# A change to a kernel

A Trainium2 kernel in Tile. Each change is traced through the code before it is run; then its result is given, and at the end why.

## The inputs

From the reference program:

~~~python
kernel_name = 'mk_macaron_d1_jaxref_r8_12f43a'
~~~

The reference program's inputs, by name, type and shape:

~~~text
L0_attn_x: float32 [8, 1024, 128]
L0_attn_w_q: float32 [128, 128]
L0_attn_w_k: float32 [128, 128]
L0_attn_w_v: float32 [128, 128]
L0_ffn_input_ids: int32 [2, 64]
L0_ffn_gate_w: float32 [16, 128]
L0_ffn_gate_b: float32 [16]
L0_ffn_w13: float32 [16, 128, 128]
L0_ffn_w2: float32 [16, 128, 64]
L0_ffn_w13_s: float32 [128, 128]
L0_ffn_w2_s: float32 [128, 64]
~~~

## The kernel

This version passes the check below. Parts that the changes do not touch are left out, as marked.

~~~python
import math
from contextlib import ExitStack
# ... lines 3 to 11 stand in the diff
PSUM = bass.MemoryType.PSUM
P = 128
TOPK = 4
ROUTE_SCALE = 2.5
LN_EPS = 1e-5
TAKEN = 3.0e38
PAD = -3.0e38
MASKED = -1.0e30
@with_exitstack
def kernel_body(
    ctx: ExitStack,
    tc: tile.TileContext,
    x: bass.AP,
    w_qkv: bass.AP,
    gate_w: bass.AP,
    gate_b: bass.AP,
    w_gate: bass.AP,
    w_up: bass.AP,
    w_sh: bass.AP,
# ... lines 31 to 36 stand in the diff
    B, S, D = x.shape
    E = gate_w.shape[1]
    I = w_sh_down.shape[0]
    NT = S // P
    GT = 4
    NG = NT // GT
    W = GT * P
    EI = E * I
    NP = EI // P
    SCALE = 1.0 / math.sqrt(D)
# ... lines 47 to 54 stand in the diff
    dram = ctx.enter_context(tc.tile_pool(name="dram", bufs=3, space=bass.MemoryType.DRAM))
    ps_all = ctx.enter_context(tc.tile_pool(name="ps_all", bufs=1, space=PSUM))
    psum = ps_all.tile([P, 8 * W], F32, name="psum")
    def bank(i, n=1):
        return psum[:, i * W : (i + n) * W]
    held = {n: set() for n in range(8)}
    by_age = [6, 7, 1, 2, 3, 4, 5]
    now = [-1]
    def other_bank():
        for n in by_age:
            free = not held[n] & {now[0] - 1, now[0], now[0] + 1} and now[0] >= 0
            if n > 5 or free:
                by_age.remove(n)
                by_age.append(n)
                return bank(n)
    def tiles_of(ap):
        return ap.rearrange("p (j q) -> p j q", q=P)
    ident = const.tile([P, P], F32, name="ident")
    make_identity(nc, ident)
    causal = const.tile([P, P], F32, name="causal")
    make_causal_mask(nc, causal, MASKED)
# ... lines 76 to 85 stand in the diff
        if g == 0:
            xs[b] = xpool.tile([P, NT, D], F32, tag="x", name=f"x{b}")
        tiles = slice(g * GT, (g + 1) * GT)
        nc.sync.dma_start(
            out=xs[b][:, tiles, :], in_=x[b].rearrange("(t p) d -> p t d", p=P)[:, tiles, :]
        )
    load_x(0, 0)
    SW = P // GT
    gw = const.tile([P, SW], F32, name="gw")
    nc.vector.memset(gw[:, E:], 0.0)
    nc.scalar.dma_start(out=gw[:, :E], in_=gate_w)
    gb = const.tile([P, E], F32, name="gb")
    nc.scalar.dma_start(out=gb, in_=gate_b.broadcast_to([P, E]))
    ws = const.tile([P, 2 * I], F32, name="ws")
# ... lines 100 to 102 left out
    for n in range(2):
        cols = slice(n * EI // 2, (n + 1) * EI // 2)
# ... lines 105 to 108 left out
    wd = const.tile([P, NP, D], F32, name="wd")
    nc.sync.dma_start(out=wd, in_=w_down.rearrange("(n p) d -> p n d", p=P))
    wsd = const.tile([P, 2, D], F32, name="wsd")
    for n in range(2):
        rows = slice(n * I, (n + 1) * I)
        nc.vector.memset(wsd[rows, 1 - n, :], 0.0)
        nc.sync.dma_start(out=wsd[rows, n, :], in_=w_sh_down)
    wqkv = const.tile([P, 3, D], F32, name="wqkv")
    cs = const.tile([P, 2, S], F32, name="cs")
    for n in range(19):
        nc.tensor.matmul(bank(2)[:, :P], ident, ident, start=True, stop=True)
    def stats(key, b, tiles):
# ... lines 121 to 137 stand in the diff
                xn[:, j, :], xs[b][:, t, :], mvs[key][:, t, 0:1], rstd[:, j : j + 1],
                ALU.subtract, ALU.mult,
            )
        return xn
    def transposed(key, g, xn, hT):
        pt = other_bank()
        for j in range(GT):
# ... lines 145 to 150 stand in the diff
            self.key = f"f{layer}_{b}"
        def norm_a(self):
            self.rstd = deviation(self.key, self.g)
        def norm_b(self):
            self.xn = normed(self.key, self.b, self.g, self.rstd)
        def turn(self):
            self.hT = ln.tile([P, W], F32, tag="hT", name=f"hT_{self.nm}")
            transposed(self.key, self.g, self.xn, self.hT)
        def route_a(self):
            lt = other_bank()[:, :P]
            for j in range(GT):
                nc.tensor.matmul(
# ... lines 163 to 169 stand in the diff
            nc.tensor.transpose(self.lg, self.lt, ident)
        def score(self):
            self.sc = small.tile([P, GT, E], F32, tag="sc", name=f"sc_{self.nm}")
            lg = self.lg.rearrange("p (j e) -> p j e", e=SW)[:, :, :E]
            nc.scalar.activation(self.sc, lg, AF.Exp, scale=-1.0)
# ... lines 175 to 181 stand in the diff
            self.m8 = small.tile([P, GT, 8], F32, tag="m8", name=f"m8_{self.nm}")
            for j in range(GT):
                nc.vector.max(self.m8[:, j, :], self.bi[:, j, :E])
            nc.vector.memset(self.m8[:, :, TOPK:], PAD)
        def top_b(self):
            self.rp = small.tile([P, GT, E + TOPK], F32, tag="rp", name=f"rp_{self.nm}")
            for j in range(GT):
                nc.vector.match_replace(
                    self.rp[:, j, :], self.m8[:, j, :], self.bi[:, j, :], TAKEN
                )
        def top_c(self):
# ... lines 193 to 199 stand in the diff
            nc.vector.scalar_tensor_tensor(
# ... lines 201 to 222 stand in the diff
            nc.tensor.matmul(
                bank(2 * (k % 2) + 1), wg[:, units], self.hT, start=True, stop=True
# ... lines 225 to 231 stand in the diff
            if self.n > 0 or k > 0:
                self.gate(k)
            nc.tensor.matmul(u_ps, wu[:, units], self.hT, start=True, stop=True)
            sg = work.tile([P, W], F32, tag="sg", name=f"sg_{nm}")
            nc.scalar.activation(sg, g_ps, AF.Silu)
            hid = self.hidT[:, k, :]
# ... lines 238 to 244 stand in the diff
            for j in tiles:
                nc.tensor.matmul(
                    self.y_of(j), self.hidT[:, k, j * P : (j + 1) * P], wd[:, k, :],
                    start=(k == 0 and self.n == 0 and j == tiles[0]),
                    stop=(k == NP - 1 and j == tiles[-1]),
                )
        def down_shared(self, tiles=range(GT)):
            for j in tiles:
                nc.tensor.matmul(
                    self.y_of(j), self.sh[:, j * P : (j + 1) * P], wsd[:, self.n % 2, :],
                    start=(self.n > 0 and j == tiles[0]), stop=False,
                )
        def add(self, tiles=range(GT), queue=nc.sync):
            n = 0 if tiles[0] == 0 else 1
            y = tiles_of(bank(n))[:, tiles[0] : tiles[-1] + 1, :]
            ts = slice(self.g * GT + tiles[0], self.g * GT + tiles[-1] + 1)
            xg = xs[self.b][:, ts, :]
            nc.vector.scalar_tensor_tensor(xg, y, 0.5, xg, ALU.mult, ALU.add)
            if self.layer == 1:
                queue.dma_start(
                    out=out[self.b].rearrange("(t p) d -> p t d", p=P)[:, ts, :], in_=xg
                )
    class Shared:
        def __init__(self, pair):
            self.pair = pair
# ... lines 270 to 284 stand in the diff
        def deviations(self):
            self.rstd = [deviation(self.key, g) for g in range(NG)]
            b = self.b
# ... lines 288 to 294 stand in the diff
            self.xn[g] = normed(self.key, self.b, g, self.rstd[g])
        def turn(self, g):
            transposed(self.key, g, self.xn[g], self.hT[:, g * W : (g + 1) * W])
        def project(self, w, g):
# ... lines 299 to 308 stand in the diff
            nc.gpsimd.tensor_tensor(other, other, cs[:, 1, cols], ALU.mult)
            nc.gpsimd.tensor_tensor(r[:, cols], r[:, cols], other, ALU.add)
        def values(self, g):
            pv = tiles_of(other_bank())
            for j in range(GT):
                t = g * GT + j
                nc.tensor.matmul(
                    pv[:, j, :], self.hT[:, t * P : (t + 1) * P], wqkv[:, 2, :],
                    start=True, stop=True,
                )
            nc.scalar.copy(self.v[:, g * GT : (g + 1) * GT, :], pv)
    class Query:
        def __init__(self, heads, i):
            self.h, self.i, self.b = heads, i, heads.b
            self.nm = f"{heads.b}_{i}"
        def scores(self, first):
            h, i = self.h, self.i
            width = self.width = (i + 1) * P
            s = self.s = bank(first, 2)
            for c in range(0, width, W):
                e = min(c + W, width)
                nc.tensor.matmul(
                    s[:, c:e], h.q[:, i * P : width], h.k[:, c:e], start=True, stop=True
# ... lines 332 to 342 stand in the diff
            )
        def turn(self, half):
            if half == 0:
                self.prT = att.tile([P, NT, P], F32, tag="prT", name=f"prT_{self.nm}")
                rl = self.h.rl[:, self.i : self.i + 1]
                nc.vector.reciprocal(rl, rl)
            k = half * GT
            n = min(GT, self.i + 1 - k)
            if n <= 0:
                return
            tp = tiles_of(other_bank())
            for j in range(n):
                nc.tensor.transpose(
                    tp[:, j, :], self.pr[:, (k + j) * P : (k + j + 1) * P], ident
                )
            if half == 0:
                nc.scalar.copy(self.prT[:, k : k + n, :], tp[:, :n, :])
            else:
                nc.vector.tensor_copy(self.prT[:, k : k + n, :], tp[:, :n, :])
        def attend(self):
            i = self.i
            o = other_bank()[:, :D]
            for j in range(i + 1):
                nc.tensor.matmul(
                    o, self.prT[:, j, :], self.h.v[:, j, :], start=(j == 0), stop=(j == i)
                )
            xt = xs[self.b][:, i, :]
            nc.vector.scalar_tensor_tensor(
# ... lines 371 to 392 stand in the diff
    hold((1,), (NPER - 1, "D0"), (NPER - 1, "D8"))
    for p in range(NPER):
        hold((0,), (p, "U1"), (p, "D8"))
# ... lines 396 to 455 stand in the diff
        if gr.layer == 1:
            for t in range(gr.g * GT, (gr.g + 1) * GT):
                assert done[gr.b, t] < when(p - 2, "U5")
        if p % 2 == 0:
            pair = Shared(groups[p : p + 2])
# ... lines 461 to 481 stand in the diff
    at(0, "D6", lambda: stats("f0_1", 1, range(GT, NT)))
    def load_attention():
        nc.sync.dma_start(out=wqkv, in_=w_qkv)
        nc.sync.dma_start(out=cs, in_=rope)
    def run(p, slot):
        now[0] = when(p, slot)
        for f in jobs.pop((p, slot), []):
            f()
    gr = groups[0]
    stats("f0_0", 0, range(GT))
    gr.norm_a()
    gr.norm_b()
    gr.turn()
    gr.route_a()
    gr.gate(0)
    gr.route_b()
    gr.score()
    gr.top_a()
# ... lines 500 to 506 stand in the diff
    for p, gr in enumerate(groups):
        run(p, "U0")
        for k in range(NP):
            gr.up(k)
            if p == 0 and k < 2:
                run(p, f"U{k + 1}")
                if k == 1:
                    gr.weigh(k)
            else:
                gr.weigh(k)
                run(p, f"U{k + 1}")
        if p == NPER - 1:
# ... lines 519 to 533 left out
        for slot in slots:
# ... lines 535 to 548 left out
):
    import numpy as np
    import concourse.bacc as bacc
    from concourse.bass_utils import run_bass_kernel_spmd
    x = np.asarray(L0_attn_x)
    B, S, D = x.shape
    E, I2, _ = L0_ffn_w13.shape
    I = I2 // 2
    def transposed(w):
        return np.ascontiguousarray(np.asarray(w).T)
    def halves(w):
        w = np.asarray(w)
        return np.concatenate([w[0::2], w[1::2]], axis=0)
    w_qkv = np.stack(
        [transposed(halves(L0_attn_w_q)), transposed(halves(L0_attn_w_k)), transposed(L0_attn_w_v)],
# ... lines 564 to 569 stand in the diff
    cos, sin = np.cos(angle), np.sin(angle)
    rope = np.stack(
        [np.concatenate([cos, cos], axis=0), np.concatenate([sin, -sin], axis=0)], axis=1
    )
    arrays = {
        "x": x,
        "w_qkv": w_qkv,
        "gate_w": transposed(L0_ffn_gate_w),
        "gate_b": np.asarray(L0_ffn_gate_b).reshape(1, E),
        "w_gate": transposed(w13[:, :I].reshape(E * I, D)),
        "w_up": transposed(w13[:, I:].reshape(E * I, D)),
        "w_sh": transposed(L0_ffn_w13_s),
# ... lines 582 to 587 stand in the diff
    args = [
        nc.dram_tensor(name, a.shape, mybir.dt.from_np(a.dtype), kind="ExternalInput").ap()
        for name, a in arrays.items()
    ]
    args.append(nc.dram_tensor("out_x", x.shape, F32, kind="ExternalOutput").ap())
    with tile.TileContext(nc) as tc:
        kernel_body(tc, *args)
    r = run_bass_kernel_spmd(nc, [arrays], core_ids=[0])
    return r.results[0]["out_x"]
~~~

## The check

Each version is built for the chip and then run in the instruction-level simulator with its race detector on. The run must end, and the outputs must be finite and agree with the reference within bounds. A version can fail by a data race, a semaphore race, a deadlock, NaN or inf, wrong values, a read of memory that it has not written, or a refusal by the build. The simulator fills memory that was never written with NaN and refuses most reads of bytes that still belong to an earlier tile. Tile gives a tile its slot at its first write; tiles of one tag take their slots in the order in which the code first writes them, while other ready work may be reordered; a deadlock over slots is found when the kernel is built. The race detector takes semaphore waits and drains, with what follows from them, as order. Queue order serves between TensorE's matmuls and transposes, except in the row-tile case below; on another engine it does not order a compute instruction's write after an earlier compute instruction's read, whatever the distance. It also counts as data races, when nothing orders them, two engines on one PSUM bank and 32-partition quadrant, reads included; two matmuls from different row tiles of one tiling mode into one bank and quadrant; and two Pool instructions in which different Q7 cores both read or both write the same 16 partitions, the cores being counted from each operand's start partition. A wait on an engine's compute instruction covers its earlier compute instructions. Most reads of SBUF or PSUM bytes last written under another tensor's name are refused, padding included.

## Change 1, to the kernel above

~~~diff
--- before.py
+++ after.py
@@ -3,9 +3,11 @@
 import concourse.bass as bass
 import concourse.tile as tile
 from concourse import mybir
-from concourse.masks import make_causal_mask, make_identity
+from concourse.ap import dram_disjoint_views
+from concourse.masks import make_causal_mask, make_identity, make_upper_triangular
 from concourse._compat import with_exitstack
 F32 = mybir.dt.float32
+I32 = mybir.dt.int32
 AF = mybir.ActivationFunctionType
 ALU = mybir.AluOpType
 AX = mybir.AxisListType
@@ -31,6 +33,7 @@
     w_down: bass.AP,
     w_sh_down: bass.AP,
     rope: bass.AP,
+    w_table: bass.AP,
     out: bass.AP,
 ):
     nc = tc.nc
@@ -47,8 +50,10 @@
     assert D == P and 2 * I == P and NG == 2 and B == 8
     const = ctx.enter_context(tc.tile_pool(name="const", bufs=1))
     xpool = ctx.enter_context(tc.tile_pool(name="xpool", bufs=5))
+    sort = ctx.enter_context(tc.tile_pool(name="sort", bufs=2))
+    store = ctx.enter_context(tc.tile_pool(name="store", bufs=1, space=bass.MemoryType.DRAM))
     ln = ctx.enter_context(tc.tile_pool(name="ln", bufs=2))
-    small = ctx.enter_context(tc.tile_pool(name="small", bufs=3))
+    small = ctx.enter_context(tc.tile_pool(name="small", bufs=2))
     work = ctx.enter_context(tc.tile_pool(name="work", bufs=3))
     big = ctx.enter_context(tc.tile_pool(name="big", bufs=2))
     att = ctx.enter_context(tc.tile_pool(name="att", bufs=2))
@@ -76,10 +81,34 @@
     neg_half = const.tile([P, GT], F32, name="neg_half")
     nc.gpsimd.memset(neg_half, -0.5)
     biased = []
-    for n in range(2):
+    for n in range(4):
         bi = const.tile([P, GT, E + TOPK], F32, name=f"biased{n}")
         nc.gpsimd.memset(bi[:, :, E:], PAD)
         biased.append(bi)
+    tri = const.tile([P, P], F32, name="tri")
+    make_upper_triangular(nc, tri, 1.0, diag=False)
+    ones = const.tile([P, P], F32, name="ones")
+    nc.gpsimd.memset(ones, 1.0)
+    CB = 2
+    CT = CB * NT
+    NS = CT * TOPK + E
+    counts_i = const.tile([P, CT], I32, name="counts_i")
+    nc.gpsimd.iota(counts_i, pattern=[[P, CT]], base=0, channel_multiplier=0)
+    number_i = const.tile([P, 1], I32, name="number_i")
+    nc.gpsimd.iota(number_i, pattern=[[0, 1]], base=0, channel_multiplier=1)
+    counts = const.tile([P, CT], F32, name="counts")
+    nc.gpsimd.tensor_copy(counts, counts_i)
+    number = const.tile([P, 1], F32, name="number")
+    nc.gpsimd.tensor_copy(number, number_i)
+    LEAD = 8
+    sums = []
+    for n in range(2):
+        sm = const.tile([P, LEAD + CT, E], F32, name=f"sums{n}")
+        nc.gpsimd.memset(sm[:, :LEAD, :], 0.0)
+        es = const.tile([P, LEAD + E], F32, name=f"esums{n}")
+        nc.gpsimd.memset(es[:, :LEAD], 0.0)
+        sums.append((sm, es))
+    zeros = sums[0][0][:, :LEAD, :].rearrange("p t e -> p (t e)")
     ctx.enter_context(tc.manual_schedule())
     xs, mvs = [None] * B, {}
     def load_x(b, g):
@@ -121,17 +150,17 @@
         if key not in mvs:
             mvs[key] = small.tile([P, NT, 2], F32, tag="mv", name=f"mv_{key}", bufs=16)
         for t in tiles:
-            st = small.tile([P, 6], F32, tag="st", name=f"st_{key}_{t}")
+            st = small.tile([P, 6], F32, tag="st", name=f"st_{key}_{t}", bufs=3)
             nc.vector.bn_stats(st, xs[b][:, t, :])
             nc.vector.bn_aggr(mvs[key][:, t, :], st)
     def deviation(key, g):
         tiles = slice(g * GT, (g + 1) * GT)
-        rstd = small.tile([P, GT], F32, tag="rstd", name=f"rs_{key}_{g}")
+        rstd = small.tile([P, GT], F32, tag="rstd", name=f"rs_{key}_{g}", bufs=6)
         nc.vector.tensor_scalar(rstd, mvs[key][:, tiles, 1], LN_EPS, None, ALU.add)
         nc.gpsimd.tensor_tensor(rstd, rstd, neg_half, ALU.pow)
         return rstd
-    def normed(key, b, g, rstd):
-        xn = ln.tile([P, GT, D], F32, tag=f"xn{key[0]}", name=f"xn_{key}_{g}")
+    def normed(key, b, g, rstd, tag="xn", bufs=3):
+        xn = ln.tile([P, GT, D], F32, tag=tag, name=f"xn_{key}_{g}", bufs=bufs)
         for j in range(GT):
             t = g * GT + j
             nc.vector.tensor_scalar(
@@ -145,6 +174,7 @@
             nc.tensor.transpose(tiles_of(pt)[:, j, :], xn[:, j, :], ident)
         nc.scalar.copy(hT, pt)
     class Group:
+        chunk = None
         def __init__(self, layer, b, g, n):
             self.layer, self.b, self.g, self.n = layer, b, g, n
             self.nm = f"{layer}_{b}_{g}"
@@ -163,7 +193,7 @@
                     lt[j * SW : (j + 1) * SW, :], gw, self.hT[:, j * P : (j + 1) * P],
                     start=True, stop=True, tile_position=(0, j * SW),
                 )
-            self.lt = small.tile([P, P], F32, tag="lt", name=f"lt_{self.nm}", bufs=2)
+            self.lt = small.tile([P, P], F32, tag="lt", name=f"lt_{self.nm}", bufs=1)
             nc.scalar.copy(self.lt, lt)
         def route_b(self):
             self.lg = other_bank()[:, :P]
@@ -175,7 +205,7 @@
         def top_a(self):
             nc.vector.tensor_scalar(self.sc, self.sc, 1.0, None, ALU.add)
             nc.vector.reciprocal(self.sc, self.sc)
-            self.bi = biased[self.n % 2]
+            self.bi = biased[self.n % 2 + (2 if self.chunk else 0)]
             nc.vector.tensor_tensor(
                 self.bi[:, :, :E], self.sc, gb.unsqueeze(1).broadcast_to([P, GT, E]), ALU.add
             )
@@ -193,7 +223,7 @@
             sel = small.tile([P, GT, E], F32, tag="sel", name=f"sel_{self.nm}")
             nc.vector.tensor_tensor(sel, self.rp[:, :, :E], self.bi[:, :, :E], ALU.not_equal)
             nc.vector.tensor_tensor(sel, sel, self.sc, ALU.mult)
-            tot = small.tile([P, GT], F32, tag="tot", name=f"tot_{self.nm}")
+            tot = small.tile([P, GT], F32, tag="tot", name=f"tot_{self.nm}", bufs=3)
             nc.vector.tensor_reduce(tot, sel, AX.X, ALU.add)
             nc.vector.reciprocal(tot, tot)
             self.comb = small.tile([P, E, GT], F32, tag="comb", name=f"comb_{self.nm}")
@@ -201,22 +231,27 @@
                 self.comb.rearrange("p e t -> p t e"), sel, ROUTE_SCALE,
                 tot.unsqueeze(2).broadcast_to([P, GT, E]), ALU.mult, ALU.mult,
             )
-        def spread(self, parts=2):
+        def spread(self):
             n = E * GT
             ct = other_bank()[:, :P]
             nc.tensor.transpose(ct[:n, :], self.comb.rearrange("p e t -> p (e t)"), ident)
-            cT = small.tile([P, P], F32, tag="cT", name=f"cT_{self.nm}", bufs=2)
+            cT = small.tile([P, P], F32, tag="cT", name=f"cT_{self.nm}", bufs=1)
             nc.scalar.copy(cT[:n, :], ct[:n, :])
             cd = dram.tile([E, W], F32, tag="cd", name=f"cd_{self.nm}")
             nc.sync.dma_start(out=cd.rearrange("e (t p) -> (e t) p", p=P), in_=cT[:n, :])
-            pairs = cd.rearrange("(n h) s -> h n s", h=2)
-            self.cb = big.tile([P, NP, W], F32, tag="cb", name=f"cb_{self.nm}")
+            self.pairs = cd.rearrange("(n h) s -> h n s", h=2)
+            self.cb = [None] * 2
+        def load_weights(self, half, parts=1):
+            N = NP // 2
+            cb = big.tile([P, N, W], F32, tag="cb", name=f"cb_{self.nm}_{half}")
+            self.cb[half] = cb
             for q in range(parts):
-                ns = slice(q * NP // parts, (q + 1) * NP // parts)
+                ns = slice(q * N // parts, (q + 1) * N // parts)
+                src = slice(half * N + ns.start, half * N + ns.stop)
                 for h in range(2):
                     nc.sync.dma_start(
-                        out=self.cb[h * I : (h + 1) * I, ns, :],
-                        in_=pairs[h, ns, :].unsqueeze(0).broadcast_to([I, NP // parts, W]),
+                        out=cb[h * I : (h + 1) * I, ns, :],
+                        in_=self.pairs[h, src, :].unsqueeze(0).broadcast_to([I, N // parts, W]),
                     )
         def gate(self, k):
             units = slice(k * P, (k + 1) * P)
@@ -225,7 +260,7 @@
             )
         def up(self, k):
             if k == 0:
-                self.hidT = big.tile([P, NP, W], F32, tag="hidT", name=f"hidT_{self.nm}")
+                self.hidT = big.tile([P, NP, W], F32, tag="hidT", name=f"hidT_{self.nm}", bufs=1)
             nm = f"{self.nm}_{k}"
             units = slice(k * P, (k + 1) * P)
             g_ps, u_ps = bank(2 * (k % 2) + 1), bank(2 * (k % 2))
@@ -238,7 +273,9 @@
             nc.vector.tensor_tensor(hid, u_ps, sg, ALU.mult)
         def weigh(self, k):
             hid = self.hidT[:, k, :]
-            nc.gpsimd.tensor_tensor(hid, hid, self.cb[:, k, :], ALU.mult)
+            cb = self.cb[2 * k // NP][:, k % (NP // 2), :]
+            engine = nc.vector if self.n >= NPER - 4 and k % 2 else nc.gpsimd
+            engine.tensor_tensor(hid, hid, cb, ALU.mult)
         def y_of(self, j):
             return bank(0 if self.n < NPER - 1 or j < GT // 2 else 1)[:, j * P : (j + 1) * P]
         def down(self, k, tiles=range(GT)):
@@ -270,15 +307,242 @@
         def up(self):
             self.h = work.tile([P, W], F32, tag="sh", name=f"sh_{self.pair[0].nm}", bufs=1)
             for n, gr in enumerate(self.pair):
-                nc.tensor.matmul(bank(5 - n), ws, gr.hT, start=True, stop=True)
-            for n, gr in enumerate(self.pair):
-                s_ps = bank(5 - n)
+                s_ps = other_bank()
+                nc.tensor.matmul(s_ps, ws, gr.hT, start=True, stop=True)
                 ss = work.tile([P, W], F32, tag="sg", name=f"ss_{gr.nm}")
                 nc.scalar.activation(ss[I:, :], s_ps[:I, :], AF.Silu)
                 nc.vector.tensor_tensor(
                     self.h[n * I : (n + 1) * I, :], s_ps[I:, :], ss[I:, :], ALU.mult
                 )
                 gr.sh = self.h
+    class SortedGroup(Group):
+        def __init__(self, layer, b, g, n, chunk):
+            super().__init__(layer, b, g, n)
+            self.chunk = chunk
+            self.tiles = slice(n * GT, (n + 1) * GT)
+        def norm_b(self):
+            self.xn = normed(self.key, self.b, self.g, self.rstd, "xnc", CB * NG + 2)
+        def turn(self):
+            self.hT = ln.tile([P, W], F32, tag="hTs", name=f"hT_{self.nm}", bufs=3)
+            transposed(self.key, self.g, self.xn, self.hT)
+        def top_c(self):
+            chosen = self.chunk.chosen[:, self.tiles, :]
+            nc.vector.tensor_tensor(chosen, self.rp[:, :, :E], self.bi[:, :, :E], ALU.not_equal)
+            sel = small.tile([P, GT, E], F32, tag="sel", name=f"sel_{self.nm}")
+            nc.vector.tensor_tensor(sel, chosen, self.sc, ALU.mult)
+            tot = small.tile([P, GT], F32, tag="tot", name=f"tot_{self.nm}", bufs=3)
+            nc.vector.tensor_reduce(tot, sel, AX.X, ALU.add)
+            nc.vector.reciprocal(tot, tot)
+            nc.vector.scalar_tensor_tensor(
+                self.chunk.comb[:, self.tiles, :], sel, 0.5 * ROUTE_SCALE,
+                tot.unsqueeze(2).broadcast_to([P, GT, E]), ALU.mult, ALU.mult,
+            )
+        def shared_up(self):
+            p = other_bank()
+            nc.tensor.matmul(p, ws, self.hT, start=True, stop=True)
+            ss = work.tile([P, W], F32, tag="sg", name=f"ss_{self.nm}")
+            nc.scalar.activation(ss[I:, :], p[:I, :], AF.Silu)
+            self.h = work.tile([P, W], F32, tag="hs", name=f"sh_{self.nm}", bufs=2)
+            nc.vector.tensor_tensor(self.h[:I, :], p[I:, :], ss[I:, :], ALU.mult)
+        def shared(self):
+            y = other_bank()
+            for j in range(GT):
+                cols = slice(j * P, (j + 1) * P)
+                nc.tensor.matmul(
+                    y[:, cols], self.h[:I, cols], wsd[:I, 0, :], start=True, stop=True
+                )
+            tiles = slice(self.g * GT, (self.g + 1) * GT)
+            xg = xs[self.b][:, tiles, :]
+            nc.vector.scalar_tensor_tensor(xg, tiles_of(y), 0.5, xg, ALU.mult, ALU.add)
+            self.kept = dram.tile([P, GT, D], F32, tag="kept", name=f"kept_{self.nm}", bufs=8)
+            nc.sync.dma_start(out=self.kept, in_=xg)
+        def fetch(self):
+            self.x = sort.tile([P, GT, D], F32, tag="xr", name=f"xr_{self.nm}", bufs=1)
+            nc.sync.dma_start(out=self.x, in_=self.kept)
+        def gather(self, j, k):
+            if k == 0:
+                self.got = sort.tile([P, TOPK, D], F32, tag="got", name=f"got_{self.nm}_{j}")
+            t = self.n * GT + j
+            nc.gpsimd.indirect_dma_start(
+                out=self.got[:, k, :], out_offset=None, in_=self.chunk.results,
+                in_offset=bass.IndirectOffsetOnAxis(ap=self.chunk.place[:, t, k : k + 1], axis=0),
+            )
+        def gathered(self, j):
+            t = self.n * GT + j
+            xt = self.x[:, j, :]
+            for k in range(TOPK):
+                nc.vector.scalar_tensor_tensor(
+                    xt, self.got[:, k, :], self.chunk.weight[:, t, k : k + 1], xt,
+                    ALU.mult, ALU.add,
+                )
+            if j == GT - 1:
+                tiles = slice(self.g * GT, (self.g + 1) * GT)
+                nc.sync.dma_start(
+                    out=out[self.b].rearrange("(t p) d -> p t d", p=P)[:, tiles, :], in_=self.x
+                )
+    class Chunk:
+        def __init__(self, n, layer, batches):
+            self.n = n
+            self.groups = [
+                SortedGroup(layer, b, g, NG * m + g, self)
+                for m, b in enumerate(batches) for g in range(NG)
+            ]
+            self.rows = store.tile([NS * P, D], F32, name=f"rows{n}")
+            self.views = dram_disjoint_views(self.rows, CT * TOPK)
+            self.results = store.tile([NS * P, D], F32, name=f"results{n}")
+        def clear(self, part, parts):
+            n = NS * P // parts
+            nc.sync.dma_start(
+                out=self.rows[part * n : (part + 1) * n, :].rearrange("(p a) d -> p a d", p=P),
+                in_=zeros.unsqueeze(1).broadcast_to([P, n // P, D]),
+            )
+        def begin(self):
+            n = self.n
+            self.chosen = sort.tile([P, CT, E], F32, tag="chosen", name=f"chosen{n}", bufs=1)
+            self.comb = sort.tile([P, CT, E], F32, tag="combc", name=f"combc{n}", bufs=1)
+        def sums_of(self, k, steps, first):
+            for m, d in enumerate(steps):
+                a, b = sums[m % 2][k], sums[(m + 1) % 2][k]
+                n = a.shape[1] - LEAD
+                nc.vector.tensor_tensor(
+                    b[:, LEAD:], a[:, LEAD:], a[:, LEAD - d : LEAD - d + n], ALU.add
+                )
+            return sums[len(steps) % 2][k]
+        def count(self):
+            flat = self.chosen.rearrange("p t e -> p (t e)")
+            pk = other_bank()
+            n = CT * E
+            nc.tensor.matmul(pk[:, :n], ones, flat, start=True, stop=True)
+            nc.tensor.matmul(pk[:, n : 2 * n], tri, flat, start=True, stop=True)
+            nc.vector.tensor_copy(
+                sums[0][0][:, LEAD:, :], pk[:, :n].rearrange("p (t e) -> p t e", e=E)
+            )
+            at = self.at = sort.tile([P, CT, E], F32, tag="at", name=f"at{self.n}", bufs=1)
+            run_ = self.sums_of(0, (1, 2, 4, 8), None)
+            nc.vector.tensor_tensor(
+                at, pk[:, n : 2 * n].rearrange("p (t e) -> p t e", e=E),
+                run_[:, LEAD - 1 : LEAD - 1 + CT, :], ALU.add,
+            )
+            tot = run_[:, LEAD + CT - 1, :]
+            above = work.tile([P, E, CT], F32, tag="sg", name=f"above{self.n}")
+            nc.vector.tensor_tensor(
+                above, tot.unsqueeze(2).broadcast_to([P, E, CT]),
+                counts.unsqueeze(1).broadcast_to([P, E, CT]), ALU.is_gt,
+            )
+            nc.vector.tensor_reduce(sums[0][1][:, LEAD:], above, AX.X, ALU.add)
+            ends = self.ends = self.sums_of(1, (1, 2, 4, 8), None)
+            base = small.tile([P, E], F32, tag="base", name=f"base{self.n}", bufs=1)
+            nc.vector.tensor_scalar(
+                base, ends[:, LEAD - 1 : LEAD - 1 + E], float(P), 1.0, ALU.mult, ALU.add
+            )
+            upto = small.tile([P, E], F32, tag="upto", name=f"upto{self.n}", bufs=1)
+            nc.vector.tensor_scalar(upto, ends[:, LEAD:], number, None, ALU.is_le)
+            owner = small.tile([P, 1], F32, tag="owner", name=f"owner{self.n}", bufs=1)
+            nc.vector.tensor_reduce(owner, upto, AX.X, ALU.add)
+            self.owners = small.tile([P, SW], F32, tag="owners", name=f"ows{self.n}", bufs=1)
+            nc.vector.tensor_scalar(
+                self.owners, owner.broadcast_to([P, SW]), E - 1.0, None, ALU.min
+            )
+            nc.vector.tensor_tensor(
+                at, at, base.unsqueeze(1).broadcast_to([P, CT, E]), ALU.add
+            )
+            nc.vector.tensor_tensor(at, at, self.chosen, ALU.mult)
+        def places(self):
+            self.top = sort.tile([P, CT, 8], F32, tag="top8", name=f"top8_{self.n}")
+            for t in range(CT):
+                nc.vector.max(self.top[:, t, :], self.at[:, t, :])
+            self.place = sort.tile([P, CT, TOPK], I32, tag="place", name=f"place{self.n}")
+            nc.vector.tensor_scalar(
+                self.place, self.top[:, :, :TOPK], -1.0, None, ALU.add
+            )
+            op = other_bank()[:SW, :P]
+            nc.tensor.matmul(op, self.owners, ident, start=True, stop=True)
+            self.owner = sort.tile([1, P], I32, tag="owner", name=f"owner_i{self.n}")
+            nc.vector.tensor_scalar(self.owner, op[:1, :], float(D), None, ALU.mult)
+        def weights(self, m):
+            if m == 0:
+                self.weight = sort.tile([P, CT, TOPK], F32, tag="wk", name=f"wk{self.n}")
+            tiles = slice(m * GT, (m + 1) * GT)
+            eq = work.tile([P, GT, TOPK, E], F32, tag="sg", name=f"eq{self.n}_{m}")
+            shape = [P, GT, TOPK, E]
+            nc.vector.tensor_tensor(
+                eq, self.at[:, tiles, :].unsqueeze(2).broadcast_to(shape),
+                self.top[:, tiles, :TOPK].unsqueeze(3).broadcast_to(shape), ALU.is_equal,
+            )
+            nc.vector.tensor_tensor(
+                eq, eq, self.comb[:, tiles, :].unsqueeze(2).broadcast_to(shape), ALU.mult
+            )
+            nc.vector.tensor_reduce(self.weight[:, tiles, :], eq, AX.X, ALU.add)
+        def scatter(self, t, k):
+            nc.gpsimd.indirect_dma_start(
+                out=self.views[t * TOPK + k],
+                out_offset=bass.IndirectOffsetOnAxis(ap=self.place[:, t, k : k + 1], axis=0),
+                in_=self.groups[t // GT].xn[:, t % GT, :], in_offset=None,
+            )
+    class Rows:
+        def __init__(self, chunk, i):
+            self.chunk, self.i, self.nm = chunk, i, f"{chunk.n}_{i}"
+        def load(self):
+            self.x, self.w = [], []
+            for h in range(2):
+                q = 2 * self.i + h
+                x = sort.tile([P, GT, D], F32, tag="xs", name=f"xs{self.nm}_{h}")
+                nc.sync.dma_start(
+                    out=x,
+                    in_=self.chunk.rows[q * W : (q + 1) * W, :].rearrange("(t p) d -> p t d", p=P),
+                )
+                w = sort.tile([P, GT, 2 * D], F32, tag="wt", name=f"wt{self.nm}_{h}", bufs=4)
+                _, rows = nc.values_load_multi_w_load_instructions(
+                    self.chunk.owner[0:1, q * GT : (q + 1) * GT], engines=[mybir.EngineType.SP],
+                    min_val=0, max_val=(E - 1) * D,
+                    skip_runtime_bounds_check_because="the owner is held below the number of experts",
+                )
+                for j, row in enumerate(rows):
+                    nc.sync.dma_start(out=w[:, j, :], in_=w_table[bass.ds(row, D), :])
+                self.x.append(x)
+                self.w.append(w)
+        def turn(self):
+            self.hT = []
+            for h in range(2):
+                hT = ln.tile([P, W], F32, tag="hTs", name=f"hTs{self.nm}_{h}", bufs=3)
+                pt = other_bank()
+                for j in range(GT):
+                    nc.tensor.transpose(tiles_of(pt)[:, j, :], self.x[h][:, j, :], ident)
+                (nc.scalar.copy, nc.vector.tensor_copy)[h](hT, pt)
+                self.hT.append(hT)
+        def up(self):
+            self.h = work.tile([P, W], F32, tag="hs", name=f"hs{self.nm}", bufs=2)
+            for h in range(2):
+                p = other_bank()
+                for j in range(GT):
+                    cols = slice(j * P, (j + 1) * P)
+                    nc.tensor.matmul(
+                        p[:, cols], self.w[h][:, j, :D], self.hT[h][:, cols], start=True, stop=True
+                    )
+                ss = work.tile([P, W], F32, tag="sg", name=f"sq{self.nm}_{h}")
+                nc.scalar.activation(ss[I:, :], p[:I, :], AF.Silu)
+                nc.vector.tensor_tensor(
+                    self.h[h * I : (h + 1) * I, :], p[I:, :], ss[I:, :], ALU.mult
+                )
+        def down(self):
+            ps = [other_bank(), other_bank()]
+            for j in range(GT):
+                for h in range(2):
+                    rows, cols = slice(h * I, (h + 1) * I), slice(j * P, (j + 1) * P)
+                    nc.tensor.matmul(
+                        ps[h][:, cols], self.h[rows, cols], self.w[h][rows, j, D:],
+                        start=True, stop=True, tile_position=(h * I, 0),
+                    )
+            for h in range(2):
+                q = 2 * self.i + h
+                y = sort.tile([P, GT, D], F32, tag="ysb", name=f"ysb{self.nm}_{h}", bufs=2)
+                (nc.scalar.copy, nc.vector.tensor_copy)[h](y, tiles_of(ps[h]))
+                nc.sync.dma_start(
+                    out=self.chunk.results[q * W : (q + 1) * W, :].rearrange(
+                        "(t p) d -> p t d", p=P
+                    ),
+                    in_=y,
+                )
     class Heads:
         def __init__(self, b):
             self.b, self.key = b, f"a{b}"
@@ -288,7 +552,7 @@
             self.q = att.tile([P, S], F32, tag="q", name=f"q_{b}")
             self.k = att.tile([P, S], F32, tag="k", name=f"k_{b}")
             self.v = att.tile([P, NT, D], F32, tag="v", name=f"v_{b}")
-            self.rl = small.tile([P, NT], F32, tag="rl", name=f"rl_{b}")
+            self.rl = small.tile([P, NT], F32, tag="rl", name=f"rl_{b}", bufs=3)
             self.hT = ln.tile([P, S], F32, tag="hTa", name=f"hT_{self.key}", bufs=1)
             self.xn = [None] * NG
         def norm(self, g):
@@ -299,10 +563,10 @@
             nm = f"{'qk'[w]}_{self.b}_{g}"
             r = (self.q, self.k)[w]
             cols = slice(g * W, (g + 1) * W)
-            p = bank(5 - w)
+            p = other_bank()
             nc.tensor.matmul(p, wqkv[:, w, :], self.hT[:, cols], start=True, stop=True)
             H = D // 2
-            other = work.tile([P, W], F32, tag="ot", name=f"o_{nm}", bufs=2)
+            other = work.tile([P, W], F32, tag="sg", name=f"o_{nm}")
             nc.scalar.copy(other[:H, :], p[H:, :])
             nc.scalar.copy(other[H:, :], p[:H, :])
             nc.vector.tensor_tensor(r[:, cols], p, cs[:, 0, cols], ALU.mult)
@@ -332,11 +596,11 @@
                 )
             diag = s[:, i * P : width]
             nc.vector.tensor_tensor(diag, diag, causal, ALU.add)
-            top = self.top = small.tile([P, 1], F32, tag="top", name=f"top_{self.nm}")
+            top = self.top = small.tile([P, 1], F32, tag="top", name=f"top_{self.nm}", bufs=4)
             nc.vector.tensor_reduce(top, s[:, :width], AX.X, ALU.max)
             nc.vector.tensor_scalar(top, top, -SCALE, None, ALU.mult)
         def exp(self):
-            self.pr = att.tile([P, S], F32, tag="pr", name=f"pr_{self.nm}", bufs=3)
+            self.pr = att.tile([P, S], F32, tag="pr", name=f"pr_{self.nm}")
             nc.scalar.activation(
                 self.pr[:, : self.width], self.s[:, : self.width], AF.Exp, bias=self.top,
                 scale=SCALE, accum_out=self.h.rl[:, self.i : self.i + 1],
@@ -371,22 +635,24 @@
                 xt, o, self.h.rl[:, i : i + 1], xt, ALU.mult, ALU.add
             )
             stats(f"f1_{self.b}", self.b, [i])
-    LAG = 4
-    order = [(0, b) for b in range(LAG)]
-    for b in range(LAG, B):
-        order += [(1, b - LAG), (0, b)]
-    order += [(1, b) for b in range(B - LAG, B)]
+    SCATTER = (58, 50)
+    GATHER = ((18 * 16 + 11, 50), (18 * 19 + 8, 58))
+    SORTED = 2 * CB
+    order = [(0, b) for b in range(B)] + [(1, b) for b in range(SORTED, B)]
     NPER = NG * len(order)
     groups = [
         Group(layer, b, g, 2 * n + g) for n, (layer, b) in enumerate(order) for g in range(NG)
     ]
     heads = [Heads(b) for b in range(B)]
+    chunks = [Chunk(n, 1, range(n * CB, (n + 1) * CB)) for n in range(SORTED // CB)]
     jobs = {}
     def at(p, slot, *fs):
         jobs.setdefault((p, slot), []).extend(fs)
     slots = [f"U{k}" for k in range(NP + 1)] + [f"D{k}" for k in range(NP + 1)]
     def when(p, slot):
         return p * len(slots) + slots.index(slot)
+    def place_of(n):
+        return n // len(slots), slots[n % len(slots)]
     def hold(banks, first, last):
         for n in banks:
             held[n] |= set(range(when(*first), when(*last) + 1))
@@ -396,60 +662,49 @@
         hold((1,), (p, "U1"), (p, "U8"))
         hold((2, 3), (p, "U1"), (p, "D1"))
     turn_of = {(gr.layer, gr.b, gr.g): p for p, gr in enumerate(groups)}
-    queue = [(b, i) for b in range(B) for i in range(NT)]
     starts, done = {}, {}
-    for p in range(3, 29):
-        for n in range(2 if p in (15, 21) or (p % 2 == 0 and p != 26) else 3):
-            if not queue:
-                continue
-            b, i = queue.pop(0)
-            starts.setdefault(b, p)
-            q = Query(heads[b], i)
-            s, first, e, t0, t1, a = (
-                ((p, "U7"), 4, (p, "D0"), (p, "D3"), (p, "D5"), (p, "D7")),
-                ((p, "D2"), 2, (p, "D5"), (p, "D8"), (p + 1, "U0"), (p + 1, "U2")),
-                ((p, "D4"), 4, (p, "D7"), (p + 1, "U3"), (p + 1, "U4"), (p + 1, "U5")),
-            )[n]
-            at(*s, lambda q=q, first=first: q.scores(first))
-            hold((first, first + 1), s, e)
-            at(*e, q.exp)
-            at(*t0, lambda q=q: q.turn(0))
-            at(*t1, lambda q=q: q.turn(1))
-            at(*a, q.attend)
-            done[b, i] = when(*a)
-    assert not queue
+    for n in range(B * NT):
+        b, i, p = n // NT, n % NT, 3 + n // 4
+        starts.setdefault(b, p)
+        q = Query(heads[b], i)
+        s, first, e, t0, t1, a = (
+            ((p, "U2"), 4, (p, "U4"), (p, "U6"), (p, "U7"), (p, "D0")),
+            ((p, "U6"), 4, (p, "U8"), (p, "D2"), (p, "D3"), (p, "D5")),
+            ((p, "D2"), 2, (p, "D4"), (p, "D7"), (p, "D8"), (p + 1, "U1")),
+            ((p, "D5"), 4, (p, "D7"), (p + 1, "U2"), (p + 1, "U3"), (p + 1, "U5")),
+        )[n % 4]
+        at(*s, lambda q=q, first=first: q.scores(first))
+        hold((first, first + 1), s, e)
+        at(*e, q.exp)
+        at(*t0, lambda q=q: q.turn(0))
+        at(*t1, lambda q=q: q.turn(1))
+        at(*a, q.attend)
+        done[b, i] = when(*a)
     for b in range(B):
         h, st = heads[b], starts[b]
-        ready = when(turn_of[0, b, 1] + 1, "U7")
-        if b == 0:
-            p0, p1 = st - 1, st - 1
-            places = ("U8", "D0", "D2", "D3", "D5", "D6", "D7", "D8")
-        else:
-            p0, p1 = st - 2, st - 1
-            places = ("D0", "D3", "D5", "D8", "U1", "U4", "U5", "U6")
-        assert ready < when(p0, places[0])
-        at(p0, places[0], h.deviations)
-        at(p0, places[1], lambda h=h: h.norm(0))
-        at(p0, places[2], lambda h=h: h.norm(1))
-        at(p0, places[3], lambda h=h: h.turn(0))
-        at(p1, places[4], lambda h=h: h.turn(1))
+        p = st - 1
+        assert when(turn_of[0, b, 1] + 1, "U7") < when(p, "U8")
+        at(p, "U8", h.deviations)
+        at(p, "D0", lambda h=h: h.norm(0))
+        at(p, "D2", lambda h=h: h.norm(1))
+        at(p, "D3", lambda h=h: h.turn(0))
+        at(p, "D5", lambda h=h: h.turn(1))
         for w in range(2):
-            for p, slot, g in ((p1, places[5 + w], 0), (st, ("U4", "U5")[w], 1)):
-                at(p, slot, lambda h=h, w=w, g=g: h.project(w, g))
-                hold((5 - w,), (p, slot), (p, slot))
-        at(p1, places[7], lambda h=h: h.values(0))
+            at(p, ("D6", "D7")[w], lambda h=h, w=w: h.project(w, 0))
+            at(st, ("U4", "U5")[w], lambda h=h, w=w: h.project(w, 1))
+        at(p, "D8", lambda h=h: h.values(0))
         at(st, "U6", lambda h=h: h.values(1))
     for p, gr in enumerate(groups):
         steps = (
             gr.norm_a, gr.norm_b, gr.turn, gr.route_a, gr.route_b, gr.score, gr.top_a, gr.top_b,
-            gr.top_c, gr.spread,
+            gr.top_c, gr.spread, lambda gr=gr: gr.load_weights(0), lambda gr=gr: gr.load_weights(1),
         )
         if p == 1:
             steps = steps[1:]
-            places = [(0, s) for s in ("U3", "U5", "U6", "U8", "D0", "D1", "D2", "D3", "D6")]
+            places = [(0, s) for s in ("U3", "U5", "U6", "U8", "D0", "D1", "D2", "D3", "D4", "D5", "D6")]
         else:
             places = [(p - 2, s) for s in ("U5", "D1", "D4", "D5", "D7", "D7", "D8", "D8")]
-            places += [(p - 1, "U1"), (p - 1, "U3")]
+            places += [(p - 1, "U1"), (p - 1, "U3"), (p - 1, "U6"), (p - 1, "D3")]
         if p > 0:
             for f, place in zip(steps, places):
                 at(*place, f)
@@ -461,21 +716,67 @@
             if p == 0:
                 at(0, "D0", pair.up)
                 at(0, "D3", gr.down_shared)
-                hold((4, 5), (0, "D0"), (0, "D1"))
             else:
                 jobs[p, "U0"] = [pair.up] + jobs.get((p, "U0"), [])
-                hold((4, 5), (p, "U0"), (p, "U1"))
         if gr.layer == 0:
             t = gr.g * GT
             for s in ("U5", "U7"):
                 at(p + 1, s, lambda b=gr.b, t=t: stats(f"a{b}", b, (t, t + 1)))
                 t += 2
+    PER = len(slots)
+    for c, chunk in enumerate(chunks):
+        first = 5 + 4 * c
+        at(first, "U6", chunk.begin)
+        for m, gr in enumerate(chunk.groups):
+            p = first + m
+            for t in range(gr.g * GT, (gr.g + 1) * GT):
+                assert done[gr.b, t] < when(p, "U6"), (gr.b, t)
+            steps = (
+                gr.norm_a, gr.norm_b, gr.turn, gr.route_a, gr.shared_up, gr.route_b, gr.score,
+                gr.shared, gr.top_a, gr.top_b, gr.top_c,
+            )
+            places = ("U6", "U7", "D0", "D1", "D2", "D3", "D3", "D4", "D4", "D5", "D6")
+            for f, s in zip(steps, places):
+                at(p, s, f)
+        p = first + 3
+        at(p, "D7", chunk.count)
+        at(p, "D8", chunk.places)
+        for m in range(CB * NG):
+            at(p + 1, f"U{m + 3}", lambda chunk=chunk, m=m: chunk.weights(m))
+        for n in range(10):
+            at(first - 4 + n // 3, f"D{n % 3 + 2}", lambda chunk=chunk, n=n: chunk.clear(n, 10))
+        n0 = when(p + 1, "U0")
+        for n in range(CT * TOPK):
+            at(*place_of(n0 + n * SCATTER[c] // 64), lambda chunk=chunk, n=n: chunk.scatter(n // TOPK, n % TOPK))
+        n1 = n0 + SCATTER[c] + 3
+        for i in range(NS // 8):
+            r = Rows(chunk, i)
+            m = n1 + 3 + 3 * i
+            at(*place_of(m - 3), r.load)
+            at(*place_of(m), r.turn)
+            at(*place_of(m + 1), r.up)
+            at(*place_of(m + 3), r.down)
+        n2 = max(n1 + 3 + 3 * (NS // 8) + 2, GATHER[c][0])
+        for m, gr in enumerate(chunk.groups):
+            for j in range(GT):
+                for k in range(TOPK):
+                    n = (m * GT + j) * TOPK + k
+                    if j == 0 and k == 2:
+                        at(*place_of(n2 + n * GATHER[c][1] // 64), gr.fetch)
+                    at(
+                        *place_of(n2 + n * GATHER[c][1] // 64),
+                        lambda gr=gr, j=j, k=k: gr.gather(j, k),
+                    )
+                at(
+                    *place_of(n2 + n * GATHER[c][1] // 64 + 2),
+                    lambda gr=gr, j=j: gr.gathered(j),
+                )
     for b in range(2, B):
         p = turn_of[0, b, 0]
         for g in range(NG):
-            at(p - 4, "D8", lambda b=b, g=g: load_x(b, g))
+            at(p - 3, "D2", lambda b=b, g=g: load_x(b, g))
             at(
-                p + g - 3, "D6",
+                p + g - 3, "D8" if g == 0 else "D6",
                 lambda b=b, g=g: stats(f"f0_{b}", b, range(g * GT, (g + 1) * GT)),
             )
     at(0, "U4", lambda: stats("f0_1", 1, range(GT)))
@@ -500,7 +801,7 @@
     gr.top_b()
     gr.top_c()
     jobs[0, "U2"] = [
-        lambda: gr0.spread(4), lambda: stats("f0_0", 0, range(GT, NT)), groups[1].norm_a,
+        lambda: gr0.spread(), lambda: gr0.load_weights(0, 2), lambda: gr0.load_weights(1, 2), lambda: stats("f0_0", 0, range(GT, NT)), groups[1].norm_a,
         lambda: load_x(1, 1), load_attention, lambda: gr0.weigh(0),
     ] + jobs.get((0, "U2"), [])
     gr0 = gr
@@ -564,6 +865,7 @@
         axis=1,
     )
     w13 = np.asarray(L0_ffn_w13)
+    w2t = np.asarray(L0_ffn_w2).transpose(0, 2, 1)
     i = np.arange(D // 2, dtype=np.float32)
     theta = np.power(np.float32(10000.0), np.float32(-2.0) * (i - np.float32(1.0)) / np.float32(D))
     angle = np.arange(S, dtype=np.float32)[None, :] * theta[:, None]
@@ -582,6 +884,9 @@
         "w_down": np.asarray(L0_ffn_w2).transpose(0, 2, 1).reshape(E * I, D),
         "w_sh_down": transposed(L0_ffn_w2_s),
         "rope": rope,
+        "w_table": np.concatenate(
+            [w13.transpose(0, 2, 1)] + [np.concatenate([w2t, w2t], axis=1)], axis=2
+        ).reshape(E * D, 2 * D),
     }
     arrays = {f"in_{name}": np.ascontiguousarray(a) for name, a in arrays.items()}
     nc = bacc.Bacc("TRN2", target_bir_lowering=False, num_devices=1)
~~~

### Trace

1. Hunks in order.
- Imports, `I32`, argument `w_table`; pools `sort` (2), `store` (DRAM); `small` goes 3 to 2.
- `biased` 2 to 4; new constants `tri`, `ones`, `counts`, `number`, `sums`, `zeros`.
- `st`, `rstd`, `tot`, `rl`, `top` get their own bufs; tag `xn` is shared by FFN and attention, 3 slots; `lt`, `cT`, `hidT` 1 slot.
- `cb` splits into halves through `load_weights`; `weigh` partly on VectorE.
- `Shared.up` and `project` use `other_bank()`; `other` joins tag `sg`; `pr` 2 slots.
- New `SortedGroup`, `Chunk`, `Rows`: indirect scatter and gather, DRAM `rows`, `results`, `kept`.
- New order, four queries a period, chunk jobs, moved `load_x`; host builds `w_table`.

2. Constants. `NG == 2` gives NT=8, S=1024; I=64. Slots are `2*(NP+1)`; "D8" and the factor 18 in `GATHER` give NP=8, so E=16. CT=16, NS=80, NPER=24, last slot 431. `zeros` is 8×16=128=D wide.

3. SBUF per partition, KiB. const: ident, causal, tri, ones, ws 2.5; wg, wu, wd 12; wsd 1; wqkv 1.5; cs 8; biased 1.25; sums 3.2; rest about 0.4: 30. xpool 20. sort: xr 2, got 4, xs 4, wt 16, ysb 4, chosen/combc/at 3, top8 1, place 0.5, owner 1, wk 0.5: 36. ln: xn 6, xnc 12, hTs 6, hT 4, hTa 4: 32. work: sg 6, sh 2, hs 4: 12. big: cb 16, hidT 16: 32. att: q, k, v, pr, prT at 8: 40. small, in bytes: mv 1024, st 96, rstd 192, lt 512, sc 512, m8 256, rp 640, sel 512, tot 96, comb 512, cT 512, base/upto/owner/owners 288, rl 96, top 128: 5376. Total about 207.3 against about 208 usable by the Trainium skill, SBUF — State Buffer. The wg and wu lines are left out, so the byte sum cannot be closed; the estimate fits by under 1 KiB.

4. Do all jobs run? Chunk 0: n0=when(9,U0)=162, n1=223, last `down` 223+3+24... with i=9, m=253, `down` at 256; n2=max(258,299)=299; last gather 299+63·50//64=348. Chunk 1: n0=234, n1=287, last `down` 320, n2=350, last gather 407, `gathered` 409. All lie before period 23 (slot 414).

5. x slots (5). x5 loads at p=10−3=7, D2, and needs x0. The last use of x0 is `shared` of chunk 0 group 1 at (6,D4). x6 at (9,D2) follows x1's last use at (8,D4); x7 at (11,D2) follows x2 at (10,D4). Stats for g=0 moved to D8, after the load.

6. Routing asserts. done[0,3]=(4,U5) < (5,U6); done[0,7]=(5,U5) < (6,U6); done[1,3]=(6,U5) < (7,U6). For layer 1, b=4, p=16: done[4,3]=(12,U5) < (14,U5).

7. Tag `xn`, 3 slots. Group xn lives D1 to D4; attention xn0 D0 to D3, xn1 D2 to D5: three live. `xnc`, 6 slots: the seventh tile (chunk 1 group 2, (11,U7)=205) needs group 0's, whose scatters end at 162+15·58//64=175. The eighth (223) needs group 1's, ending 190.

8. `cb` halves, 2 slots. Half 0 of group p is written at (p−1,U6); group p−1's half 0 is last read by `weigh(3)`, before U4. Half 1 at (p−1,D3) follows `weigh(7)`. For p=1 they come at D5, D6. `hidT` with one slot waits for the previous `down` matmuls, earlier on TensorE.

9. `other_bank` lifetimes. Banks 6 and 7 always qualify, so consecutive calls differ; `down`'s two row tiles take different banks. The only result carried across calls is `self.lg`: `route_b` and `score` sit adjacent in one slot (D3 sorted, D7 dense). For p=1 `route_b` is at (0,D0), `score` at D1. `pair.up` was appended for p=0 first, so its two calls precede `route_b`. `down_shared` (0,D3) takes no new bank. Holds cover scores: bank 4 from U2 to U4, U6 to U8, D5 to D7; bank 2 from D2 to D4. A borrowed bank is read within its own slot.

10. Tag `hTs`, 3 slots. `Rows.turn` makes two, read by `up` one slot later. Chunk 0 rows run 226 to 256; chunk 1's last group turns at (12,D0)=225, read until D2=227. Rows turn at 226 takes the other two slots: three live, fits. `hs` (2): group h written 227, read 229; rows h written 227 after it, read 229; next at 230.

11. `xs` (2): `load` i+1 at m, appended after `turn` i at m, so readers precede. `wt` (4): load i+2 at m+3 is appended after `down` i at m+3. `got` (2): `gathered(j)` comes 2 slots after its last gather; tile j+2 starts about 4 slots after. `xr` (1): `gathered(3)` at last gather+2; the next `fetch` is three gathers on. Chunk 0, m=0: n=15 gives 11+2=13; n=18 gives 14. m=1: 24+2=26, n=34 gives 26; same slot, with `gathered` appended first. m=2: 36+2=38, n=50 gives 39. Chunk 1: 15/16, 30/30, 44/45. `self.got` is one attribute, however: `gathered(j)` runs after gather(j+1,0) may have rebound it.

12. Following that. Chunk 0, m=0, j=0: last gather n=3 at offset 150//64=2, `gathered(0)` at offset 4. `gather(1,0)`, n=4, is at 200//64=3 and executes `self.got = sort.tile(...)`. `gather(1,1)`, n=5, at 250//64=3. At offset 4 the list holds `gathered(0)` first, then n=6 (300//64=4). `gathered(0)` evaluates `self.got[:, k, :]` at run time, slot 303, and so reads got_1: k=0,1 hold tile 1's rows, k=2,3 are not yet written. got_1 is the tag's second tile, in a slot not used before by this tag. The read at k=2 hits unwritten bytes, or bytes of another name. Only j=3 reads the right tile, as the next gather belongs to another group. `Rows` has one object per i and escapes this.

13. Earlier places, briefly. Sorting: inclusive scan 1,2,4,8 over 16 tiles with 8 zero leads ends in sums[0]; `run_[LEAD-1:]` is exclusive; places reach at most 80·128−1. `clear` zeroes 10×1024 rows at periods 1 to 4 before scatters; ordering between `rows` and the disjoint views rests on builder lines not printed. `results` is fully written by 10×2×512 rows. `ss[I:]` shares its quadrant with `p[I:]`, which is in PSUM. `wsd[:I,0,:]` holds `w_sh_down`. `op` is 32 partitions; `w_table` rows give K=128 up and duplicated down halves at partitions 0 and 64.

14. Weighing. The space margin is thin but estimated to fit, and the view ordering is unproven. The rebinding of `self.got` is fixed by trace order on every schedule: the first `gathered(0)` reads columns k=2,3 of got_1 before their gathers. The forecast is a refused read of unwritten memory, with NaN as the alternative and wrong values behind it.

Verdict before the run: it reads memory that it has not written, or goes out of bounds (chance of passing: 4 in 100).

### Result

The version read memory that it had not written, or went out of bounds.

~~~text
RuntimeError: Attempt to read data for sbuf tensor got_1_0_0_1_7027 (id: 1206) accessed memory that's uninitialized
~~~

## Trying a fix

Step 12 found this: `got_1_0_0_1` is layer 1, batch 0, group 0, `j` = 1, the tile that `gathered(0)` reads through the rebound `self.got`. The message prints no column. A repair can keep one handle per `j` for `gather` and `gathered`; the schedule can stay.

~~~diff
--- before.py
+++ after.py
@@ -321,4 +321,5 @@
             self.chunk = chunk
             self.tiles = slice(n * GT, (n + 1) * GT)
+            self.got = [None] * GT
         def norm_b(self):
             self.xn = normed(self.key, self.b, self.g, self.rstd, "xnc", CB * NG + 2)
@@ -362,8 +363,8 @@
         def gather(self, j, k):
             if k == 0:
-                self.got = sort.tile([P, TOPK, D], F32, tag="got", name=f"got_{self.nm}_{j}")
+                self.got[j] = sort.tile([P, TOPK, D], F32, tag="got", name=f"got_{self.nm}_{j}")
             t = self.n * GT + j
             nc.gpsimd.indirect_dma_start(
-                out=self.got[:, k, :], out_offset=None, in_=self.chunk.results,
+                out=self.got[j][:, k, :], out_offset=None, in_=self.chunk.results,
                 in_offset=bass.IndirectOffsetOnAxis(ap=self.chunk.place[:, t, k : k + 1], axis=0),
             )
@@ -373,5 +374,5 @@
             for k in range(TOPK):
                 nc.vector.scalar_tensor_tensor(
-                    xt, self.got[:, k, :], self.chunk.weight[:, t, k : k + 1], xt,
+                    xt, self.got[j][:, k, :], self.chunk.weight[:, t, k : k + 1], xt,
                     ALU.mult, ALU.add,
                 )
~~~

Each `gathered(j)` now reads the tile its own four gathers filled. Two slots of tag `got` suffice: tile `j` + 2 is first written five gathers after the last gather of tile `j`, at least three schedule slots on, while `gathered(j)` stands two on. No space is added. What remains open is a fault hidden behind the stop: a race between `rows` and its views, or wrong values. The run reached chunk 0's results, which favours a pass. Chance of passing: 75 in 100.

The patched version passed the check.

The run confirms the diagnosis: with one handle per `j`, the check passes, and no other fault that the check sees was hidden behind the first. The patch cures the fault; it adds no order and gives up no overlap or part of the change. It shows nothing of a chip, where the patched version was not run. The change's other hunks passed together, so none is proven alone.

## Why change 1 failed

The code decides this case: `self.got` is one attribute per group, and the scheduled lambdas look it up when `run` calls them, not when `at` files them. A method filed ahead of its call sees the latest binding. These lines are new with the change; the kernel before it had no gathers.

A chip would be harmed too (not run): tiles j=0 to 2 of each sorted group would add the next tile's expert rows and stale bytes under their own weights.

The trace in hindsight. Step 12 decided it.

Step 9 is false three times. "`route_b` is at (0,D0), `score` at D1": they are at U8 and D0. "its two calls precede `route_b`": they fall between `route_b` and `score`. "read within its own slot": that `lg` is read one slot later. `by_age` rotation keeps those calls off its bank.

Step 4's "223+3+24" should be 223+3+27=253.

Step 10's "rows h written 227 after it" has the order reversed. Chunk 0's `Rows.up` is appended to slot 227 in the c=0 pass, before chunk 1's `shared_up` in the c=1 pass, so the rows' `hs` tile is written first. Both tiles are read at 229 and the next is written at 230, so two slots still serve.

Step 2 inferred E=16 from constants; step 3 rested on left-out `wg`/`wu` lines, and step 8's place of the `down` matmuls on left-out lines too; step 13's periods 1 to 4 for `clear` are those of chunk 0, while chunk 1 clears in periods 5 to 8; step 13 left view ordering to unprinted builder code. The build fitted, which settles space. The patched version differs only in `got`, so view ordering satisfies the checker, though that settles nothing about the chip. The trace named no second fault.

To carry over. Where a kernel schedules an object's methods as deferred jobs and a method rebinds an attribute to a new tile per index, compare the slot of each rebinding, and within one slot its place in the list of jobs, with that of each delayed reader. If the next index's allocation comes first, the reader gets the wrong tile.
